# A change to a kernel

A Trainium2 kernel in Tile. Each change is traced through the code before it is run; then its result is given, and at the end why.

## The inputs

From the reference program:

~~~python
kernel_name = 'mk_xattn_seq_d4_seqx_r8_47b00c'
~~~

The reference program's inputs, by name, type and shape:

~~~text
x: float32 [16, 56, 256]
ctx_1024: float32 [16, 1500, 128]
pos_1xS: int32 [1, 56]
mask_BxS2_bk0: bool [16, 1500]
mask_BxS_ik0: int32 [16, 56]
L0_xattn_W_mem: float32 [256, 128]
L0_xattn_W_gate: float32 [256, 512]
L0_xattn_b_gate: float32 [256]
L0_xattn_norm_w: float32 [256]
L1_xattn_ln_q_g: float32 [256]
L1_xattn_ln_q_b: float32 [256]
L1_xattn_Wq: float32 [256, 1024]
L1_xattn_Wkv: float32 [128, 2048]
L1_xattn_Wo: float32 [1024, 256]
L1_xattn_attn_gate: float32 [1]
L1_xattn_ln_ff_g: float32 [256]
L1_xattn_ln_ff_b: float32 [256]
L1_xattn_W1: float32 [256, 1024]
L1_xattn_W2: float32 [1024, 256]
L1_xattn_ff_gate: float32 [1]
L2_xattn_ln_in_w: float32 [256]
L2_xattn_ln_post_attn_w: float32 [256]
L2_xattn_ln_post_cross_w: float32 [256]
L2_xattn_v_qkv: float32 [256, 768]
L2_xattn_l_qkv: float32 [256, 768]
L2_xattn_v_dense: float32 [256, 256]
L2_xattn_l_dense: float32 [256, 256]
L2_xattn_cq_w: float32 [256, 128]
L2_xattn_ckv_w: float32 [128, 256]
L2_xattn_cdense_w: float32 [128, 256]
L2_xattn_v_gate: float32 [256, 688]
L2_xattn_v_up: float32 [256, 688]
L2_xattn_v_down: float32 [688, 256]
L2_xattn_l_gate: float32 [256, 688]
L2_xattn_l_up: float32 [256, 688]
L2_xattn_l_down: float32 [688, 256]
L3_xattn_ln_q_g: float32 [256]
L3_xattn_ln_q_b: float32 [256]
L3_xattn_Wq: float32 [256, 1024]
L3_xattn_Wkv: float32 [128, 2048]
L3_xattn_Wo: float32 [1024, 256]
L3_xattn_attn_gate: float32 [1]
L3_xattn_ln_ff_g: float32 [256]
L3_xattn_ln_ff_b: float32 [256]
L3_xattn_W1: float32 [256, 1024]
L3_xattn_W2: float32 [1024, 256]
L3_xattn_ff_gate: float32 [1]
~~~

## The kernel

This version passes the check below.

~~~python
from contextlib import ExitStack
from functools import partial
import concourse.bass as bass
import concourse.tile as tile
from concourse import mybir
from concourse.masks import make_identity
from concourse._compat import with_exitstack
F32 = mybir.dt.float32
BF16 = mybir.dt.bfloat16
I32 = mybir.dt.int32
U32 = mybir.dt.uint32
U8 = mybir.dt.uint8
AF = mybir.ActivationFunctionType
ALU = mybir.AluOpType
AX = mybir.AxisListType
PSUM = bass.MemoryType.PSUM
B, N, M = 16, 56, 1500
D, DM = 256, 128
G = 4
NG = B // G
T = G * N
NT = G // 2
TP = 2 * N
NC, CP = 12, 125
H = 16
R = H * N
UW = 4 * N
FFI = 1024
I2 = 688
NF2 = 6
BIG = 1.0e30
VEC = {
    n: 2 * i
    for i, n in enumerate(
        [
            "L1_ln_q_g", "L1_ln_q_b", "L1_ln_ff_g", "L1_ln_ff_b",
            "L2_ln_in_w", "L2_ln_post_cross_w", "L2_ln_post_attn_w",
            "L3_ln_q_g", "L3_ln_q_b", "L3_ln_ff_g", "L3_ln_ff_b",
        ]
    )
}
GATE = {"L1_attn": 0, "L1_ff": 1, "L3_attn": 2, "L3_ff": 3}
@with_exitstack
def tile_kernel(ctx: ExitStack, tc: tile.TileContext, a, layers=4, groups=NG):
    nc = tc.nc
    const = ctx.enter_context(tc.tile_pool(name="const", bufs=1))
    wpool = ctx.enter_context(tc.tile_pool(name="w", bufs=4))
    kpool = ctx.enter_context(tc.tile_pool(name="ctxp", bufs=2))
    big = ctx.enter_context(tc.tile_pool(name="big", bufs=2))
    ppool = ctx.enter_context(tc.tile_pool(name="pp", bufs=3))
    spool = ctx.enter_context(tc.tile_pool(name="sums", bufs=2))
    xpool = ctx.enter_context(tc.tile_pool(name="xp", bufs=2))
    small = ctx.enter_context(tc.tile_pool(name="small", bufs=12))
    ps_s = ctx.enter_context(tc.tile_pool(name="ps_s", bufs=3, space=PSUM))
    ps_t = ctx.enter_context(tc.tile_pool(name="ps_t", bufs=1, space=PSUM))
    ps_o = ctx.enter_context(tc.tile_pool(name="ps_o", bufs=2, space=PSUM))
    ps_m = ctx.enter_context(tc.tile_pool(name="ps_m", bufs=2, space=PSUM))
    def psum(pool, tag):
        return pool.tile([128, 512], F32, tag=tag, name=tag)
    def mm():
        return psum(ps_m, "mm")
    def stat(w):
        return small.tile([128, w], F32, tag="stat", name="stat", padded_shape=[128, 16])
    def load_kt(b):
        kt = kpool.tile([DM, M], F32, tag="kt", name="kt")
        nc.sync.dma_start(kt, a["ctxT"][b])
        return kt
    def load_kv(b):
        kv = kpool.tile([CP, NC, DM], F32, tag="kv", name="kv")
        nc.sync.dma_start(kv, a["ctx"][b])
        return kv
    def room(name):
        return ppool.tile([128, NC * UW], F32, tag="x", name=name)
    def load_w(*parts, tag="w", bufs=None):
        w = wpool.tile([128, 2048], F32, tag=tag, bufs=bufs, name=tag)
        got, at = [], 0
        for src, c, f in parts:
            view = w[:, at : at + c * f].rearrange("p (c f) -> p c f", c=c)
            rows = src.shape[0]
            full = rows // 128
            nc.sync.dma_start(
                view[:, :full, :], src[: full * 128, :].rearrange("(c p) f -> p c f", p=128)
            )
            if rows % 128:
                nc.sync.dma_start(view[: rows % 128, full, :], src[full * 128 :, :])
            got.append(view)
            at += c * f
        return got
    xs = []
    for gi in range(groups):
        x = const.tile([TP, NT, D], F32, name=f"x{gi}")
        nc.sync.dma_start(x, a["x"][gi * T : (gi + 1) * T, :].rearrange("(i p) d -> p i d", p=TP))
        xs.append(x)
    ident = const.tile([128, 128], F32, name="ident")
    make_identity(nc, ident)
    hm = const.tile([128, 24], F32, name="hm")
    nc.sync.dma_start(hm, a["head_masks"])
    m_self, m_cross = hm[:, 0:8], hm[:, 8:24]
    causal = const.tile([TP, N], F32, name="causal")
    nc.sync.dma_start(causal, a["causal"])
    vecs = const.tile([128, 22], F32, name="vecs")
    nc.sync.dma_start(vecs, a["vecs"])
    gates = const.tile([128, 4], F32, name="gates")
    nc.sync.dma_start(gates, a["gates"].to_broadcast([128, 4]))
    nc.scalar.activation(gates, gates, AF.Tanh)
    nw_b = const.tile([TP, D], F32, name="nw_b")
    nc.sync.dma_start(nw_b, a["norm_w"].to_broadcast([TP, D]))
    bg_b = const.tile([TP, D], F32, name="bg_b")
    nc.sync.dma_start(bg_b, a["b_gate"].to_broadcast([TP, D]))
    eps5 = const.tile([128, 1], F32, name="eps5")
    nc.vector.memset(eps5, 1e-5)
    eps6 = const.tile([128, 1], F32, name="eps6")
    nc.vector.memset(eps6, 1e-6)
    mask8 = const.tile([CP, B, NC], U8, name="mask8")
    nc.sync.dma_start(mask8, a["mask_k"])
    mcol = const.tile([CP, B, NC], F32, name="mcol")
    nc.vector.tensor_scalar(mcol, mask8, BIG, -BIG, ALU.mult, ALU.add)
    ones = const.tile([CP, 128], F32, name="ones")
    nc.vector.memset(ones, 1.0)
    vm = const.tile([128, B, N], BF16, name="vm")
    nvm = const.tile([128, B, N], BF16, name="nvm")
    tt = room("tt").bitcast(I32)
    nc.sync.dma_start(tt[:, : B * N], a["token_types"].to_broadcast([128, B * N]))
    is1 = room("is1")
    nc.vector.tensor_scalar(is1[:, : B * N], tt[:, : B * N], 1.0, None, ALU.is_equal)
    is1v = is1[:, : B * N].rearrange("p (b n) -> p b n", b=B)
    nc.vector.memset(vm, 0.0)
    nc.vector.tensor_mul(vm[:, :, : N - 1], is1v[:, :, : N - 1], is1v[:, :, 1:])
    nc.vector.tensor_scalar(nvm, vm, -1.0, 1.0, ALU.mult, ALU.add)
    rope = const.tile([TP, 32], F32, name="rope")
    tab = const.tile([N, 33], F32, name="tab")
    nc.sync.dma_start(tab, a["rope_table"])
    posi = const.tile([N, N], I32, name="posi")
    nc.sync.dma_start(posi, a["positions"].to_broadcast([N, N]))
    posf = const.tile([N, N], F32, name="posf")
    nc.vector.tensor_copy(posf, posi)
    wrap = const.tile([N, N], F32, name="wrap")
    nc.vector.tensor_scalar(wrap, posf, 0.0, float(N), ALU.is_lt, ALU.mult)
    nc.vector.tensor_add(posf, posf, wrap)
    nc.vector.tensor_scalar(posf, posf, 0.0, float(N - 1), ALU.max, ALU.min)
    pick = const.tile([N, 2, N], F32, name="pick")
    for i in range(2):
        nc.vector.tensor_scalar(pick[:, i, :], posf, tab[:, 32:33], None, ALU.is_equal)
    rp = mm()
    nc.tensor.matmul(
        rp[:TP, :32], pick.rearrange("p i n -> p (i n)"), tab[:, 0:32], start=True, stop=True
    )
    nc.vector.tensor_copy(rope, rp[:TP, :32])
    def scalar_copy(out, in_, scale=1.0):
        nc.scalar.activation(out, in_, AF.Copy, scale=scale)
    def to_T(xn):
        p = mm()
        for c in range(2):
            for i in range(NT):
                nc.tensor.transpose(
                    p[:, c * T + i * TP : c * T + (i + 1) * TP],
                    xn[:, i, c * 128 : (c + 1) * 128],
                    ident[:TP, :TP],
                )
        return p[:, : 2 * T].rearrange("p (c t) -> p c t", c=2)
    def layernorm_T(x, g, b):
        st = stat(NT * 6)[:TP]
        mv = stat(NT * 2)[:TP]
        for i in range(NT):
            nc.vector.bn_stats(st[:, i * 6 : i * 6 + 6], x[:, i, :])
            nc.vector.bn_aggr(mv[:, i * 2 : i * 2 + 2], st[:, i * 6 : i * 6 + 6])
        rstd = stat(NT)[:TP]
        nc.scalar.activation(
            rstd, mv.rearrange("p (i s) -> p i s", s=2)[:, :, 1], AF.Sqrt, bias=eps5[:TP]
        )
        nc.vector.reciprocal(rstd, rstd)
        xn = xpool.tile([TP, NT, D], F32, tag="xn", name="xn")
        for i in range(NT):
            nc.vector.tensor_scalar(
                xn[:, i, :], x[:, i, :], mv[:, 2 * i : 2 * i + 1], rstd[:, i : i + 1],
                ALU.subtract, ALU.mult,
            )
        p = to_T(xn)
        xT = xpool.tile([128, 2, T], F32, tag="xT", bufs=5, name="xT")
        gc, bc = VEC[g], VEC[b]
        for c in range(2):
            nc.vector.tensor_scalar(
                xT[:, c, :], p[:, c, :], vecs[:, gc + c : gc + c + 1],
                vecs[:, bc + c : bc + c + 1], ALU.mult, ALU.add,
            )
        return xT
    def rms_rstd(x):
        ss = stat(NT)[:TP]
        sq = xpool.tile([TP, NT, D], F32, tag="xn", name="sq")
        for i in range(NT):
            nc.scalar.activation(sq[:, i, :], x[:, i, :], AF.Square, accum_out=ss[:, i : i + 1])
        rstd = stat(NT)[:TP]
        nc.scalar.activation(rstd, ss, AF.Sqrt, bias=eps6[:TP], scale=1.0 / D)
        nc.vector.reciprocal(rstd, rstd)
        return rstd
    def rmsnorm_T(x, w, gi, masked):
        rstd = rms_rstd(x)
        xn = xpool.tile([TP, NT, D], F32, tag="xn", name="xn")
        for i in range(NT):
            nc.vector.tensor_scalar(
                xn[:, i, :], x[:, i, :], rstd[:, i : i + 1], None, ALU.mult
            )
        p = to_T(xn)
        wc = VEC[w]
        if not masked:
            xT = xpool.tile([128, 2, T], F32, tag="xT", bufs=5, name="xT")
            for c in range(2):
                nc.vector.tensor_scalar(
                    xT[:, c, :], p[:, c, :], vecs[:, wc + c : wc + c + 1], None, ALU.mult
                )
            return xT
        out = []
        for m in (vm, nvm):
            xT = xpool.tile([128, 2, T], F32, tag="xT", bufs=5, name="xT")
            mrow = m[:, gi * G : (gi + 1) * G, :].rearrange("p b n -> p (b n)")
            for c in range(2):
                nc.vector.scalar_tensor_tensor(
                    xT[:, c, :], p[:, c, :], vecs[:, wc + c : wc + c + 1], mrow,
                    ALU.mult, ALU.mult,
                )
            out.append(xT)
        return out
    def attend(segs, kvs, out):
        w = UW // len(segs)
        x = room("x")[:CP].rearrange("p (c r) -> p c r", c=NC)
        step = 2 if w == UW else 6
        for i, (q, kt, mask) in enumerate(segs):
            for c0 in range(0, NC, step):
                sc = psum(ps_s, "sc")
                for j in range(step):
                    c = c0 + j
                    nc.tensor.matmul(
                        sc[:CP, j * w : (j + 1) * w], kt[:, c * CP : (c + 1) * CP], q,
                        start=True, stop=True,
                    )
                src = sc[:CP, : step * w].rearrange("p (c r) -> p c r", c=step)
                dst = x[:, c0 : c0 + step, i * w : (i + 1) * w]
                on_dve = (c0 // step) % 3 == 1
                if mask is None:
                    if on_dve:
                        nc.vector.tensor_copy(dst, src)
                    else:
                        scalar_copy(dst, src)
                    continue
                for j in range(step):
                    m = mask[:, c0 + j : c0 + j + 1]
                    if on_dve:
                        nc.vector.tensor_scalar(dst[:, j], src[:, j], m, None, ALU.add)
                    else:
                        nc.scalar.activation(dst[:, j], src[:, j], AF.Identity, bias=m)
        top = spool.tile([CP, 2, UW], F32, tag="top", name="top")
        nc.vector.tensor_tensor(top, x[:, 0:2], x[:, 2:4], ALU.max)
        for c in range(4, NC, 2):
            nc.vector.tensor_tensor(top, top, x[:, c : c + 2], ALU.max)
        nc.vector.tensor_tensor(top[:, 0], top[:, 0], top[:, 1], ALU.max)
        t = psum(ps_t, "t")
        for j in range(2):
            nc.tensor.transpose(
                t[:TP, j * CP : (j + 1) * CP], top[:, 0, j * TP : (j + 1) * TP], ident[:CP, :CP]
            )
        nm = stat(2)[:TP]
        nc.vector.tensor_reduce(
            nm, t[:TP, : 2 * CP].rearrange("p (j k) -> p j k", j=2), AX.X, ALU.max, negate=True
        )
        for j in range(2):
            nc.tensor.transpose(
                t[:CP, 256 + j * TP : 256 + (j + 1) * TP],
                nm[:, j : j + 1].to_broadcast([TP, CP]), ident[:TP, :TP],
            )
        low = spool.tile([CP, UW], F32, tag="low", name="low")
        scalar_copy(low, t[:CP, 256 : 256 + UW])
        for c in range(0, NC, 3):
            part = x[:, c : c + 3]
            nc.gpsimd.tensor_tensor(
                part, part, low.unsqueeze(1).to_broadcast([CP, 3, UW]), ALU.add
            )
            nc.scalar.activation(part, part, AF.Exp)
        total = spool.tile([CP, 2, UW], F32, tag="total", name="total")
        nc.gpsimd.tensor_tensor(total, x[:, 0:2], x[:, 2:4], ALU.add)
        for c in range(4, NC, 2):
            nc.gpsimd.tensor_tensor(total, total, x[:, c : c + 2], ALU.add)
        nc.gpsimd.tensor_tensor(total[:, 0], total[:, 0], total[:, 1], ALU.add)
        o = psum(ps_o, "o")
        last = None
        for i, kv in enumerate(kvs):
            for c in range(NC):
                av = nc.tensor.matmul(
                    o[:, i * w : (i + 1) * w], kv[:, c, :], x[:, c, i * w : (i + 1) * w],
                    start=(c == 0), stop=(c == NC - 1), skip_group_check=True,
                )
                if c == 0:
                    in_order(av, last)
            last = av
        den = nc.tensor.matmul(
            o[:, 256 : 256 + UW], ones, total[:, 0], start=True, stop=True, skip_group_check=True
        )
        in_order(den, last)
        rd = spool.tile([128, UW], F32, tag="rd", name="rd")
        nc.vector.reciprocal(rd, o[:, 256 : 256 + UW])
        nc.vector.tensor_tensor(out, o[:, :UW], rd, ALU.mult)
    def in_order(later, earlier):
        if earlier is not None:
            tc.add_manual_dep(
                later.ins, earlier.ins.name,
                mybir.DependencyInfo(mybir.DependencyClass.NoSync, mybir.DependencyReason.DATA),
                reason="groups of sums in a bank",
            )
    def units(qa, kt, kv, mask, ot):
        for u in range(0, R, UW):
            attend([(qa[:, u : u + UW], kt, mask)], [kv], ot[:, u : u + UW])
    def long_tile(name):
        return big.tile([128, 1920], F32, tag="qT", name=name)
    def pre0(gi):
        x = xs[gi]
        w_mem, w_memT, w_gateT = load_w(
            (a["L0_W_mem"], 2, DM), (a["L0_W_memT"], 1, D), (a["L0_W_gateT"], 4, D)
        )
        w_memT = w_memT[:, 0, :]
        p = to_T(x)
        l0 = long_tile("l0")
        hT = l0[:, : 2 * T].rearrange("p (c t) -> p c t", c=2)
        nc.vector.tensor_copy(hT, p)
        q = mm()
        for c in range(2):
            nc.tensor.matmul(q[:, :T], w_mem[:, c, :], hT[:, c, :], start=(c == 0), stop=(c == 1))
        qT = l0[:, 2 * T : 3 * T]
        scalar_copy(qT, q[:, :T], 1.0 / 16.0)
        return hT, qT, l0[:, 3 * T : 4 * T], w_memT, w_gateT
    def att0(gi, state):
        hT, qT, cT, w_memT, w_gateT = state
        segs = [
            (qT[:, b * N : (b + 1) * N], load_kt(gi * G + b), None) for b in range(G)
        ]
        attend(segs, [load_kv(gi * G + b) for b in range(G)], cT)
    def post0(gi, state):
        x = xs[gi]
        hT, qT, cT, w_memT, w_gateT = state
        mp = mm()
        for c in range(2):
            nc.tensor.matmul(
                mp[:, c * T : (c + 1) * T], w_memT[:, c * 128 : (c + 1) * 128], cT,
                start=True, stop=True,
            )
        mT = xpool.tile([128, 2, T], F32, tag="xT", bufs=5, name="mT")
        scalar_copy(mT, mp[:, : 2 * T].rearrange("p (c t) -> p c t", c=2))
        gp = mm()
        for i in range(NT):
            for f in range(4):
                src = hT if f < 2 else mT
                nc.tensor.matmul(
                    gp[:TP, i * D : (i + 1) * D], src[:, f % 2, i * TP : (i + 1) * TP],
                    w_gateT[:, f, :], start=(f == 0), stop=(f == 3),
                )
        gate = xpool.tile([TP, NT, D], F32, tag="xn", name="gate")
        for i in range(NT):
            nc.vector.tensor_add(gate[:, i, :], gp[:TP, i * D : (i + 1) * D], bg_b)
        nc.scalar.activation(gate, gate, AF.Sigmoid)
        np_ = mm()
        for i in range(NT):
            nc.tensor.matmul(
                np_[:TP, i * D : (i + 1) * D], cT[:, i * TP : (i + 1) * TP], w_memT,
                start=True, stop=True,
            )
        nc.vector.tensor_mul(
            gate, np_[:TP, : NT * D].rearrange("p (i d) -> p i d", i=NT), gate
        )
        nc.vector.tensor_add(x, x, gate)
        rstd = rms_rstd(x)
        for i in range(NT):
            nc.vector.scalar_tensor_tensor(
                x[:, i, :], x[:, i, :], rstd[:, i : i + 1], nw_b, ALU.mult, ALU.mult
            )
    heads_w = {}
    def pre13(name, gi):
        x = xs[gi]
        if name not in heads_w:
            heads_w[name] = load_w(
                (a[name + "_WkT"], 8, DM), (a[name + "_Wv"], 1, H * 64), tag="wl", bufs=1
            )
        (wq,) = load_w((a[name + "_Wq"], 2, H * 64))
        xT = layernorm_T(x, name + "_ln_q_g", name + "_ln_q_b")
        qT = long_tile("qT")[:, : 8 * T].rearrange("p (j t) -> p j t", j=8)
        for j0 in range(0, 8, 2):
            p = mm()
            for j in range(2):
                for c in range(2):
                    nc.tensor.matmul(
                        p[:, j * T : (j + 1) * T],
                        wq[:, c, (j0 + j) * 128 : (j0 + j + 1) * 128], xT[:, c, :],
                        start=(c == 0), stop=(c == 1),
                    )
            scalar_copy(
                qT[:, j0 : j0 + 2, :], p[:, : 2 * T].rearrange("p (j t) -> p j t", j=2), 0.125
            )
        return [qT, absorbed(name, qT, 0)]
    def absorbed(name, qT, pr):
        wkT = heads_w[name][0]
        tok = slice(pr * TP, (pr + 1) * TP)
        qa = big.tile([128, 2, H, N], F32, tag="qa", name="qa")
        for e in range(2):
            for j0 in range(0, 8, 4):
                p = mm()
                for j in range(4):
                    nc.tensor.matmul(
                        p[:, j * TP : (j + 1) * TP],
                        wkT[e * 64 : (e + 1) * 64, j0 + j, :],
                        qT[e * 64 : (e + 1) * 64, j0 + j, tok],
                        start=True, stop=True,
                    )
                for b in range(2):
                    src = p[:, : 4 * TP].rearrange("p (j b n) -> p b j n", b=2, n=N)[:, b]
                    dst = qa[:, b].rearrange("p (j e) n -> p e j n", e=2)[:, e, j0 : j0 + 4]
                    if b:
                        nc.vector.tensor_copy(dst, src)
                    else:
                        scalar_copy(dst, src)
        return qa
    def att13(name, gi, state):
        qT, qa = state
        wv = heads_w[name][1][:, 0, :]
        oT = big.tile([128, 8, T], F32, tag="hT", bufs=3, name="oT")
        for pr in range(NT):
            tok = slice(pr * TP, (pr + 1) * TP)
            after = absorbed(name, qT, pr + 1) if pr + 1 < NT else None
            ot = big.tile([128, 2, H, N], F32, tag="ot", name="ot")
            for b in range(2):
                bi = gi * G + pr * 2 + b
                units(
                    qa[:, b].rearrange("p h n -> p (h n)"), load_kt(bi), load_kv(bi), mcol[:, bi],
                    ot[:, b].rearrange("p h n -> p (h n)"),
                )
            for j0 in range(0, 8, 4):
                p = mm()
                for j in range(4):
                    for e in range(2):
                        h = 2 * (j0 + j) + e
                        nc.tensor.matmul(
                            p[e * 64 : (e + 1) * 64, j * TP : (j + 1) * TP],
                            wv[:, h * 64 : (h + 1) * 64], ot[:, :, h, :],
                            start=True, stop=True,
                        )
                scalar_copy(
                    oT[:, j0 : j0 + 4, tok], p[:, : 4 * TP].rearrange("p (j t) -> p j t", j=4)
                )
            qa = after
        state.append(oT)
    def post13(name, gi, state):
        x = xs[gi]
        oT = state[2]
        gc = GATE[name + "_attn"]
        (wo,) = load_w((a[name + "_Wo"], 8, D))
        p = mm()
        for i in range(NT):
            for j in range(8):
                nc.tensor.matmul(
                    p[:TP, i * D : (i + 1) * D], oT[:, j, i * TP : (i + 1) * TP], wo[:, j, :],
                    start=(j == 0), stop=(j == 7),
                )
        xf = x.rearrange("p i d -> p (i d)")
        nc.vector.scalar_tensor_tensor(
            xf, p[:TP, : NT * D], gates[:TP, gc : gc + 1], xf, ALU.mult, ALU.add
        )
        (w1,) = load_w((a[name + "_W1"], 2, FFI))
        xT = layernorm_T(x, name + "_ln_ff_g", name + "_ln_ff_b")
        hT = big.tile([128, 8, T], F32, tag="hT", bufs=3, name="hT")
        for j0 in range(0, 8, 2):
            p = mm()
            for j in range(2):
                for c in range(2):
                    nc.tensor.matmul(
                        p[:, j * T : (j + 1) * T],
                        w1[:, c, (j0 + j) * 128 : (j0 + j + 1) * 128], xT[:, c, :],
                        start=(c == 0), stop=(c == 1),
                    )
            nc.scalar.activation(
                hT[:, j0 : j0 + 2, :], p[:, : 2 * T].rearrange("p (j t) -> p j t", j=2), AF.Gelu
            )
        (w2,) = load_w((a[name + "_W2"], 8, D))
        p = mm()
        for i in range(NT):
            for j in range(8):
                nc.tensor.matmul(
                    p[:TP, i * D : (i + 1) * D], hT[:, j, i * TP : (i + 1) * TP], w2[:, j, :],
                    start=(j == 0), stop=(j == 7),
                )
        nc.vector.scalar_tensor_tensor(
            xf, p[:TP, : NT * D], gates[:TP, gc + 1 : gc + 2], xf, ALU.mult, ALU.add
        )
    def self_attention(qT, kT, vb, b, cT):
        tok = slice(b * N, (b + 1) * N)
        sp = psum(ps_s, "sc")
        tmp = room("tmp")
        qblk = tmp[:, :R].rearrange("p (c h n) -> p c h n", c=2, h=8)
        for c in range(2):
            nc.vector.tensor_tensor(
                qblk[:, c], qT[:, c, tok].unsqueeze(1).to_broadcast([128, 8, N]),
                m_self.unsqueeze(2).to_broadcast([128, 8, N]), ALU.mult,
            )
            for j in range(4):
                at = (c * 4 + j) * N
                nc.tensor.matmul(
                    sp[:TP, at : at + N],
                    qblk[:, c, 2 * j : 2 * j + 2, :].rearrange("p h n -> p (h n)"),
                    kT[:, c, tok], start=True, stop=True,
                )
        s = tmp[:TP, R : R + 8 * N].rearrange("p (j k) -> p j k", j=8)
        nc.vector.tensor_tensor(
            s, sp[:TP, : 8 * N].rearrange("p (j k) -> p j k", j=8),
            causal.unsqueeze(1).to_broadcast([TP, 8, N]), ALU.add,
        )
        mx = stat(8)[:TP]
        nc.vector.tensor_reduce(mx, s, AX.X, ALU.max)
        nc.vector.tensor_tensor(s, s, mx.unsqueeze(2).to_broadcast([TP, 8, N]), ALU.subtract)
        nc.scalar.activation(s, s, AF.Exp)
        den = stat(8)[:TP]
        nc.vector.tensor_reduce(den, s, AX.X, ALU.add)
        nc.vector.reciprocal(den, den)
        nc.vector.tensor_tensor(s, s, den.unsqueeze(2).to_broadcast([TP, 8, N]), ALU.mult)
        pt = tmp[:N, R + 8 * N : 2 * R + 8 * N].rearrange("p (c r) -> p c r", c=2)
        for c in range(2):
            t = psum(ps_s, "sc")
            for j in range(4):
                nc.tensor.transpose(
                    t[:N, j * TP : (j + 1) * TP], s[:, c * 4 + j, :], ident[:TP, :TP]
                )
            scalar_copy(pt[:, c, :], t[:N, : 4 * TP])
            o = mm()
            nc.tensor.matmul(
                o[:, : 8 * N], vb[:, c * 128 : (c + 1) * 128], pt[:, c, :], start=True, stop=True
            )
            own_heads(o[:, : 8 * N], m_self, 8, tmp[:, 2 * R + 8 * N :], cT[:, c, tok])
    def own_heads(o, m, nh, own, out):
        own = own.rearrange("p (h n) -> p h n", h=nh)
        nc.vector.tensor_tensor(
            own, o.rearrange("p (h n) -> p h n", h=nh),
            m.unsqueeze(2).to_broadcast([128, nh, N]), ALU.mult,
        )
        nc.vector.tensor_reduce(out, own.rearrange("p h n -> p n h"), AX.X, ALU.add)
    def pre2(gi):
        x = xs[gi]
        xf = x.rearrange("p i d -> p (i d)")
        (wqv,) = load_w((a["L2_v_qkv"], 2, 3 * D))
        (wql,) = load_w((a["L2_l_qkv"], 2, 3 * D))
        vd, ld, cqw, ckT, cv, cd = load_w(
            (a["L2_v_dense"], 2, D), (a["L2_l_dense"], 2, D), (a["L2_cq_w"], 2, DM),
            (a["L2_ckT"], 1, DM), (a["L2_cv"], 1, DM), (a["L2_cdense_w"], 1, D),
        )
        xe = rmsnorm_T(x, "L2_ln_in_w", gi, True)
        experts = [(xe[0], wqv, 0), (xe[0], wqv, 1), (xe[1], wql, 0), (xe[1], wql, 1)]
        l2 = long_tile("l2")
        qkT = l2[:, : 4 * T].rearrange("p (c t) -> p c t", c=4)
        for i in range(NT):
            p = mm()
            for n, (xT, w, c) in enumerate(experts):
                nc.tensor.matmul(
                    p[:TP, :512], xT[:, c, i * TP : (i + 1) * TP], w[:, c, 0:512],
                    start=(n == 0), stop=(n == 3),
                )
            pv = p[:TP, :512].rearrange("p (h d) -> p h d", d=16)
            qk = room("qk")[:TP, :1024].rearrange("p (s h d) -> p s h d", s=2, d=16)
            def tabl(lo, hi):
                return rope[:, lo:hi].unsqueeze(1).to_broadcast([TP, 32, hi - lo])
            nc.vector.tensor_tensor(qk[:, 0], pv, tabl(0, 16), ALU.mult)
            nc.vector.tensor_tensor(qk[:, 1, :, 0:8], pv[:, :, 8:16], tabl(16, 24), ALU.mult)
            nc.vector.tensor_tensor(qk[:, 1, :, 8:16], pv[:, :, 0:8], tabl(24, 32), ALU.mult)
            nc.vector.tensor_add(qk[:, 0], qk[:, 0], qk[:, 1])
            flat = qk[:, 0].rearrange("p h d -> p (h d)")
            t = psum(ps_s, "sc")
            for c in range(4):
                nc.tensor.transpose(
                    t[:, c * TP : (c + 1) * TP], flat[:, c * 128 : (c + 1) * 128], ident[:TP, :TP]
                )
            tv = t[:, : 4 * TP].rearrange("p (c n) -> p c n", c=4)
            scalar_copy(qkT[:, 0:2, i * TP : (i + 1) * TP], tv[:, 0:2, :], 0.25)
            nc.vector.tensor_copy(qkT[:, 2:4, i * TP : (i + 1) * TP], tv[:, 2:4, :])
        v = l2[:N, 4 * T : 4 * T + G * D].rearrange("p (b d) -> p b d", b=G)
        for b0 in range(0, G, 2):
            p = mm()
            for b in range(2):
                tok = slice((b0 + b) * N, (b0 + b + 1) * N)
                for n, (xT, w, c) in enumerate(experts):
                    nc.tensor.matmul(
                        p[:N, b * D : (b + 1) * D], xT[:, c, tok], w[:, c, 512:768],
                        start=(n == 0), stop=(n == 3),
                    )
            scalar_copy(v[:, b0 : b0 + 2, :], p[:N, : 2 * D].rearrange("p (b d) -> p b d", b=2))
        cT = xpool.tile([128, 2, T], F32, tag="xT", bufs=5, name="cT")
        for b in range(G):
            self_attention(qkT[:, 0:2, :], qkT[:, 2:4, :], v[:, b, :], b, cT)
        ce = long_tile("ce")[:, : 4 * T].rearrange("p (n c t) -> p n c t", n=2, c=2)
        for n, m in enumerate((vm, nvm)):
            mrow = m[:, gi * G : (gi + 1) * G, :].rearrange("p b n -> p (b n)")
            nc.vector.tensor_tensor(
                ce[:, n], cT, mrow.unsqueeze(1).to_broadcast([128, 2, T]), ALU.mult
            )
        p = mm()
        for i in range(NT):
            for n in range(2):
                for c in range(2):
                    nc.tensor.matmul(
                        p[:TP, i * D : (i + 1) * D], ce[:, n, c, i * TP : (i + 1) * TP],
                        (vd, ld)[n][:, c, :], start=(n + c == 0), stop=(n + c == 2),
                    )
        nc.vector.tensor_add(xf, xf, p[:TP, : NT * D])
        xT = rmsnorm_T(x, "L2_ln_post_cross_w", gi, False)
        p = mm()
        for c in range(2):
            nc.tensor.matmul(p[:, :T], cqw[:, c, :], xT[:, c, :], start=(c == 0), stop=(c == 1))
        cq = xpool.tile([128, 2, T], F32, tag="cq", bufs=2, name="cq")
        scalar_copy(cq[:, 0, :], p[:, :T], 8.0 ** -0.5)
        return cq, ckT, cv, cd
    def att2(gi, state):
        x = xs[gi]
        xf = x.rearrange("p i d -> p (i d)")
        cq, ckT, cv, cd = state
        ccT = cq[:, 1, :]
        for b in range(G):
            tok = slice(b * N, (b + 1) * N)
            qblk = room("cqblk")[:, :R]
            nc.vector.tensor_tensor(
                qblk.rearrange("p (h n) -> p h n", h=H),
                cq[:, 0, tok].unsqueeze(1).to_broadcast([128, H, N]),
                m_cross.unsqueeze(2).to_broadcast([128, H, N]), ALU.mult,
            )
            qo = big.tile([128, 2, R], F32, tag="qa", name="qo")
            for hf in range(2):
                half = slice(hf * (R // 2), (hf + 1) * (R // 2))
                p = mm()
                nc.tensor.matmul(p[:, : R // 2], ckT[:, 0, :], qblk[:, half], start=True, stop=True)
                scalar_copy(qo[:, 0, half], p[:, : R // 2])
            bi = gi * G + b
            units(qo[:, 0, :], load_kt(bi), load_kv(bi), None, qo[:, 1, :])
            own = room("cown")[:, :R].rearrange("p (h n) -> p h n", h=H)
            for hf in range(2):
                p = mm()
                nc.tensor.matmul(
                    p[:, : R // 2], cv[:, 0, :], qo[:, 1, hf * (R // 2) : (hf + 1) * (R // 2)],
                    start=True, stop=True,
                )
                nc.vector.tensor_tensor(
                    own[:, hf * 8 : (hf + 1) * 8, :],
                    p[:, : R // 2].rearrange("p (h n) -> p h n", h=8),
                    m_cross[:, hf * 8 : (hf + 1) * 8].unsqueeze(2).to_broadcast([128, 8, N]),
                    ALU.mult,
                )
            nc.vector.tensor_reduce(ccT[:, tok], own.rearrange("p h n -> p n h"), AX.X, ALU.add)
        p = mm()
        for i in range(NT):
            nc.tensor.matmul(
                p[:TP, i * D : (i + 1) * D], ccT[:, i * TP : (i + 1) * TP], cd[:, 0, :],
                start=True, stop=True,
            )
        nc.vector.tensor_add(xf, xf, p[:TP, : NT * D])
    def post2(gi, state):
        x = xs[gi]
        xf = x.rearrange("p i d -> p (i d)")
        xe = rmsnorm_T(x, "L2_ln_post_attn_w", gi, True)
        hs, downs = [], []
        for n, e in enumerate("vl"):
            (wg,) = load_w((a[f"L2_{e}_gate"], 2, I2))
            (wu,) = load_w((a[f"L2_{e}_up"], 2, I2))
            hT = big.tile([128, 8, T], F32, tag="hT", bufs=3, name="h2T")
            for f in range(NF2):
                cols = slice(f * 128, min(I2, (f + 1) * 128))
                w = cols.stop - cols.start
                p = mm()
                for k, wt in enumerate((wg, wu)):
                    for c in range(2):
                        nc.tensor.matmul(
                            p[:w, k * T : (k + 1) * T], wt[:, c, cols], xe[n][:, c, :],
                            start=(c == 0), stop=(c == 1),
                        )
                nc.scalar.activation(hT[:w, f, :], p[:w, :T], AF.Silu)
                nc.vector.tensor_tensor(hT[:w, f, :], p[:w, T : 2 * T], hT[:w, f, :], ALU.mult)
            hs.append(hT)
            downs.append(load_w((a[f"L2_{e}_down"], NF2, D))[0])
        p = mm()
        for i in range(NT):
            for n in range(2):
                for f in range(NF2):
                    w = min(128, I2 - f * 128)
                    nc.tensor.matmul(
                        p[:TP, i * D : (i + 1) * D], hs[n][:w, f, i * TP : (i + 1) * TP],
                        downs[n][:w, f, :],
                        start=(n + f == 0), stop=(n == 1 and f == NF2 - 1),
                    )
        nc.vector.tensor_add(xf, xf, p[:TP, : NT * D])
    parts = [(pre0, att0, post0)]
    for name in ("L1", "L3"):
        parts.append(tuple(partial(f, name) for f in (pre13, att13, post13)))
    parts.insert(2, (pre2, att2, post2))
    items = [(*parts[l], gi) for l in range(layers) for gi in range(groups)]
    states = {0: items[0][0](items[0][3])}
    for k in range(len(items) + 1):
        if k:
            _, _, post, gi = items[k - 1]
            post(gi, states.pop(k - 1))
            if k > len(items) - groups:
                nc.sync.dma_start(
                    a["out"][gi * T : (gi + 1) * T, :].rearrange("(i p) d -> p i d", p=TP), xs[gi]
                )
        if k + 1 < len(items):
            states[k + 1] = items[k + 1][0](items[k + 1][3])
        if k < len(items):
            _, att, _, gi = items[k]
            att(gi, states[k])
def constants():
    import numpy as np
    p = np.arange(128)
    head_masks = np.concatenate(
        [p[:, None] // 16 == np.arange(8), p[:, None] // 8 == np.arange(16)], axis=1
    ).astype(np.float32)
    t = np.arange(N)
    causal = np.where(t[:, None] >= t[None, :], 0.0, -BIG).astype(np.float32)
    inv = np.float32(1.0) / np.float32(10000.0) ** (np.arange(0, 16, 2, dtype=np.float32) / np.float32(16))
    freqs = np.outer(t.astype(np.float32), inv).astype(np.float32)
    c, s = np.cos(freqs), np.sin(freqs)
    table = np.concatenate([c, c, -s, s, t[:, None]], axis=1).astype(np.float32)
    return {"head_masks": head_masks, "causal": np.concatenate([causal, causal]), "rope_table": table}
def layout(i):
    import numpy as np
    i = {k: np.asarray(v) for k, v in i.items()}
    c = i["ctx_1024"]
    out = {
        "x": i["x"].reshape(B * N, D),
        "ctx": c.reshape(B, NC, CP, DM).transpose(0, 2, 1, 3),
        "ctxT": c.transpose(0, 2, 1),
        "mask_k": np.ascontiguousarray(i["mask_BxS2_bk0"]).view(np.uint8).reshape(B, NC, CP).transpose(2, 0, 1),
        "token_types": i["mask_BxS_ik0"].reshape(1, B * N),
        "positions": i["pos_1xS"],
        "norm_w": i["L0_xattn_norm_w"].reshape(1, D),
        "b_gate": i["L0_xattn_b_gate"].reshape(1, D),
        "L0_W_mem": i["L0_xattn_W_mem"],
        "L0_W_memT": i["L0_xattn_W_mem"].T,
        "L0_W_gateT": i["L0_xattn_W_gate"].T,
        "vecs": np.concatenate(
            [i[n[:2] + "_xattn" + n[2:]].reshape(2, 128) for n in VEC]
        ).T,
        "gates": np.concatenate(
            [i[n[:2] + "_xattn" + n[2:] + "_gate"] for n in GATE]
        ).reshape(1, 4),
        "L2_ckT": i["L2_xattn_ckv_w"][:, :128].T,
        "L2_cv": i["L2_xattn_ckv_w"][:, 128:],
    }
    for l in ("L1", "L3"):
        for w in ("Wq", "Wo", "W1", "W2"):
            out[f"{l}_{w}"] = i[f"{l}_xattn_{w}"]
        out[f"{l}_WkT"] = i[f"{l}_xattn_Wkv"][:, : H * 64].T
        out[f"{l}_Wv"] = i[f"{l}_xattn_Wkv"][:, H * 64 :]
    for w in (
        "v_qkv", "l_qkv", "v_dense", "l_dense", "cq_w", "cdense_w",
        "v_gate", "v_up", "v_down", "l_gate", "l_up", "l_down",
    ):
        out[f"L2_{w}"] = i[f"L2_xattn_{w}"]
    out.update(constants())
    return {k: np.ascontiguousarray(v) for k, v in out.items()}
def kernel(**inputs):
    import concourse.bacc as _bacc
    import concourse.tile as _tile
    from concourse.bass_utils import run_bass_kernel_spmd as _run
    nc = _bacc.Bacc("TRN2", target_bir_lowering=False, num_devices=1)
    arrays, args = {}, {}
    for name, v in layout(inputs).items():
        arrays[f"in_{name}"] = v
        args[name] = nc.dram_tensor(
            f"in_{name}", v.shape, mybir.dt.from_np(v.dtype), kind="ExternalInput"
        ).ap()
    args["out"] = nc.dram_tensor("out_x", (B * N, D), F32, kind="ExternalOutput").ap()
    with _tile.TileContext(nc) as tc:
        tile_kernel(tc, args)
    r = _run(nc, [arrays], core_ids=[0])
    return r.results[0]["out_x"].reshape(B, N, D)
~~~

## The check

Each version is built for the chip and then run in the instruction-level simulator with its race detector on. The run must end, and the outputs must be finite and agree with the reference within bounds. A version can fail by a data race, a semaphore race, a deadlock, NaN or inf, wrong values, a read of memory that it has not written, or a refusal by the build. The simulator fills memory that was never written with NaN and refuses most reads of bytes that still belong to an earlier tile. Tile gives a tile its slot at its first write; tiles of one tag take their slots in the order in which the code first writes them, while other ready work may be reordered; a deadlock over slots is found when the kernel is built. The race detector takes semaphore waits and drains, with what follows from them, as order. Queue order serves between TensorE's matmuls and transposes, except in the row-tile case below; on another engine it does not order a compute instruction's write after an earlier compute instruction's read, whatever the distance. It also counts as data races, when nothing orders them, two engines on one PSUM bank and 32-partition quadrant, reads included; two matmuls from different row tiles of one tiling mode into one bank and quadrant; and two Pool instructions in which different Q7 cores both read or both write the same 16 partitions, the cores being counted from each operand's start partition. A wait on an engine's compute instruction covers its earlier compute instructions. Most reads of SBUF or PSUM bytes last written under another tensor's name are refused, padding included.

## Change 1, to the kernel above

~~~diff
--- before.py
+++ after.py
@@ -220,11 +220,20 @@
                 )
             out.append(xT)
         return out
+    put_off = []
+    def settle():
+        while put_off:
+            put_off.pop(0)()
     def attend(segs, kvs, out):
+        x, total, w = weights(segs)
+        settle()
+        put_off.append(partial(weighted_sums, x, total, w, kvs, out))
+    def weights(segs):
         w = UW // len(segs)
         x = room("x")[:CP].rearrange("p (c r) -> p c r", c=NC)
         step = 2 if w == UW else 6
         for i, (q, kt, mask) in enumerate(segs):
+            kt = kt()
             for c0 in range(0, NC, step):
                 sc = psum(ps_s, "sc")
                 for j in range(step):
@@ -280,9 +289,12 @@
         for c in range(4, NC, 2):
             nc.gpsimd.tensor_tensor(total, total, x[:, c : c + 2], ALU.add)
         nc.gpsimd.tensor_tensor(total[:, 0], total[:, 0], total[:, 1], ALU.add)
+        return x, total, w
+    def weighted_sums(x, total, w, kvs, out):
         o = psum(ps_o, "o")
         last = None
         for i, kv in enumerate(kvs):
+            kv = kv()
             for c in range(NC):
                 av = nc.tensor.matmul(
                     o[:, i * w : (i + 1) * w], kv[:, c, :], x[:, c, i * w : (i + 1) * w],
@@ -307,7 +319,9 @@
             )
     def units(qa, kt, kv, mask, ot):
         for u in range(0, R, UW):
-            attend([(qa[:, u : u + UW], kt, mask)], [kv], ot[:, u : u + UW])
+            attend([(qa[:, u : u + UW], lambda: kt, mask)], [lambda: kv], ot[:, u : u + UW])
+    def afterwards(f):
+        put_off.append(f)
     def long_tile(name):
         return big.tile([128, 1920], F32, tag="qT", name=name)
     def pre0(gi):
@@ -329,9 +343,10 @@
     def att0(gi, state):
         hT, qT, cT, w_memT, w_gateT = state
         segs = [
-            (qT[:, b * N : (b + 1) * N], load_kt(gi * G + b), None) for b in range(G)
+            (qT[:, b * N : (b + 1) * N], partial(load_kt, gi * G + b), None) for b in range(G)
         ]
-        attend(segs, [load_kv(gi * G + b) for b in range(G)], cT)
+        attend(segs, [partial(load_kv, gi * G + b) for b in range(G)], cT)
+        settle()
     def post0(gi, state):
         x = xs[gi]
         hT, qT, cT, w_memT, w_gateT = state
@@ -429,21 +444,22 @@
                     qa[:, b].rearrange("p h n -> p (h n)"), load_kt(bi), load_kv(bi), mcol[:, bi],
                     ot[:, b].rearrange("p h n -> p (h n)"),
                 )
-            for j0 in range(0, 8, 4):
-                p = mm()
-                for j in range(4):
-                    for e in range(2):
-                        h = 2 * (j0 + j) + e
-                        nc.tensor.matmul(
-                            p[e * 64 : (e + 1) * 64, j * TP : (j + 1) * TP],
-                            wv[:, h * 64 : (h + 1) * 64], ot[:, :, h, :],
-                            start=True, stop=True,
-                        )
-                scalar_copy(
-                    oT[:, j0 : j0 + 4, tok], p[:, : 4 * TP].rearrange("p (j t) -> p j t", j=4)
-                )
+            afterwards(partial(values, wv, ot, oT[:, :, tok]))
             qa = after
+        settle()
         state.append(oT)
+    def values(wv, ot, oT):
+        for j0 in range(0, 8, 4):
+            p = mm()
+            for j in range(4):
+                for e in range(2):
+                    h = 2 * (j0 + j) + e
+                    nc.tensor.matmul(
+                        p[e * 64 : (e + 1) * 64, j * TP : (j + 1) * TP],
+                        wv[:, h * 64 : (h + 1) * 64], ot[:, :, h, :],
+                        start=True, stop=True,
+                    )
+            scalar_copy(oT[:, j0 : j0 + 4], p[:, : 4 * TP].rearrange("p (j t) -> p j t", j=4))
     def post13(name, gi, state):
         x = xs[gi]
         oT = state[2]
@@ -609,6 +625,21 @@
         cq = xpool.tile([128, 2, T], F32, tag="cq", bufs=2, name="cq")
         scalar_copy(cq[:, 0, :], p[:, :T], 8.0 ** -0.5)
         return cq, ckT, cv, cd
+    def own_values(cv, sums, out):
+        own = room("cown")[:, :R].rearrange("p (h n) -> p h n", h=H)
+        for hf in range(2):
+            p = mm()
+            nc.tensor.matmul(
+                p[:, : R // 2], cv, sums[:, hf * (R // 2) : (hf + 1) * (R // 2)],
+                start=True, stop=True,
+            )
+            nc.vector.tensor_tensor(
+                own[:, hf * 8 : (hf + 1) * 8, :],
+                p[:, : R // 2].rearrange("p (h n) -> p h n", h=8),
+                m_cross[:, hf * 8 : (hf + 1) * 8].unsqueeze(2).to_broadcast([128, 8, N]),
+                ALU.mult,
+            )
+        nc.vector.tensor_reduce(out, own.rearrange("p h n -> p n h"), AX.X, ALU.add)
     def att2(gi, state):
         x = xs[gi]
         xf = x.rearrange("p i d -> p (i d)")
@@ -622,28 +653,17 @@
                 cq[:, 0, tok].unsqueeze(1).to_broadcast([128, H, N]),
                 m_cross.unsqueeze(2).to_broadcast([128, H, N]), ALU.mult,
             )
-            qo = big.tile([128, 2, R], F32, tag="qa", name="qo")
+            qo = big.tile([128, 2, R], F32, tag="qa", name="qo")[:, 0, :]
             for hf in range(2):
                 half = slice(hf * (R // 2), (hf + 1) * (R // 2))
                 p = mm()
                 nc.tensor.matmul(p[:, : R // 2], ckT[:, 0, :], qblk[:, half], start=True, stop=True)
-                scalar_copy(qo[:, 0, half], p[:, : R // 2])
+                scalar_copy(qo[:, half], p[:, : R // 2])
             bi = gi * G + b
-            units(qo[:, 0, :], load_kt(bi), load_kv(bi), None, qo[:, 1, :])
-            own = room("cown")[:, :R].rearrange("p (h n) -> p h n", h=H)
-            for hf in range(2):
-                p = mm()
-                nc.tensor.matmul(
-                    p[:, : R // 2], cv[:, 0, :], qo[:, 1, hf * (R // 2) : (hf + 1) * (R // 2)],
-                    start=True, stop=True,
-                )
-                nc.vector.tensor_tensor(
-                    own[:, hf * 8 : (hf + 1) * 8, :],
-                    p[:, : R // 2].rearrange("p (h n) -> p h n", h=8),
-                    m_cross[:, hf * 8 : (hf + 1) * 8].unsqueeze(2).to_broadcast([128, 8, N]),
-                    ALU.mult,
-                )
-            nc.vector.tensor_reduce(ccT[:, tok], own.rearrange("p h n -> p n h"), AX.X, ALU.add)
+            sums = big.tile([128, 2, R], F32, tag="ot", name="sums")[:, 0, :]
+            units(qo, load_kt(bi), load_kv(bi), None, sums)
+            afterwards(partial(own_values, cv[:, 0, :], sums, ccT[:, tok]))
+        settle()
         p = mm()
         for i in range(NT):
             nc.tensor.matmul(
~~~

### Trace

1. The diff, in order.
   - `attend` now calls `weights(segs)`, then `settle()`, then appends `weighted_sums` to the list `put_off`. Tags involved: `x` (3 slots), `top`, `low`, `total` and `rd` (2 each), `sc` (3 banks), `t` (1), `o` (2).
   - `weights` calls `kt()` per segment, and `weighted_sums` calls `kv()` per item. `units` wraps ready tiles in lambdas.
   - `afterwards` appends to the same list.
   - `att0` passes partials of the loaders and settles at its end.
   - `att13` defers its `wv` products into `values`, which writes a view `oT[:, :, tok]`.
   - `own_values` takes over the tail of `att2`. `qo` keeps tag `qa`, first half only; `sums` is a new tile of tag `ot`.

2. Does each deferred call hold the right objects? `lambda: kt` closes over the parameter of one `units` call, which nothing in `units` rebinds. `weights` rebinds its own loop variable with `kt = kt()`, once per segment tuple. `partial(load_kt, gi * G + b)` binds the number at creation. `partial(values, wv, ot, oT[:, :, tok])` and `partial(own_values, cv[:, 0, :], sums, ccT[:, tok])` bind values before the next trip. No late binding is left.

3. Order of the list, by hand for `att13`, NT = 2, four units per batch (R/UW = 896/224), eight per pair.
   - Unit 0: weights 0, settle finds nothing, append sums 0.
   - Unit 1: weights 1, settle emits sums 0, append sums 1.
   - Unit 7: weights 7, sums 6 emitted, sums 7 appended; then `values` of pair 0 is appended.
   - Pair 1, unit 0: weights 8, then sums 7, then `values(0)`, then sums 8 appended.
   - End: `settle()` emits sums 15 and `values(1)`, then `state.append(oT)`.

   So all 224-column stripes of `ot` are traced before `values` reads `ot[:, :, h, :]`, and `post13` reads `oT` after both. Tile sees those as ordinary write-then-read dependencies.

4. Slots of tags `x` and `total`. First writes run x0, x1, x2 and so on; x(i) is read last by sums i, traced after weights i+1 and before weights i+2. At most two stay needed in program order. `total` has exactly two slots: total(i+2) takes the slot of total(i), whose last reader, the `den` matmul of sums i, is already traced. The added lifetime fits.

5. Could `att2` run out of `x` slots, with `cqblk` and `cown` in the same tag? First writes around a batch boundary: x2, x3, cqblk', x0', cown, x1'. With x2 and x3 held, cqblk' takes the third slot, freed by sums 1. x0' takes that of x2, since sums 2 were emitted in unit 3. `cown` comes after sums 3 inside `settle`, when x3 is no longer needed, nor is cqblk', whose readers are the two `ckT` matmuls; so `cown` and x1' each find a slot. Last batch: the final `settle` emits sums 3 and `own_values`, with only x3 live. Each wait is on work traced earlier, so no cycle forms here.

6. Tag `qa`, two slots. In `att13` of group g, slots are held by qa(g, pair 0) and by qa(g+1) from `pre13`; `absorbed(name, qT, pr + 1)` wants a third before the units of pair 0 are traced. Can the deferral close a loop through the `mm` banks? The blocked copies hold both `mm` banks until qa(g, 0) is released. Its readers are the score matmuls of units 0 to 7. Those need `sc`, `x`, `t`, `total`, and the sums 0 to 6 between them need `o`, `rd`, `kv`, `ot`. None uses `mm`. `values(0)` does, but it follows unit 8's weights and no unit of pair 0 waits on it. So the readers finish, the slot frees, `absorbed` goes on, then `values(0)` gets banks in tag order.

7. `qa` in `att2` of the last group, where `pre13` of L3 holds one slot. qo(b+1) takes the slot of qo(b), now read only by the scores; the last reader is weights 3 of b, traced before. The `mm` banks waiting for those copies are not needed by these scores. Good: the move of sums out of `qo` shortens that lifetime.

8. Tag `ot`. In `att13` ot(1) is first written by sums 8, after `values(0)`; two slots suffice. In `att2` sums(b+1) is first written after `own_values(b)`. The tile has the same shape `[128, 2, R]` as the tag, so SBUF does not grow. The half `[:, 1]` of both `qo` and `sums` is never written; is it read? `own_values` reads columns 0 to 447 and 448 to 895 of `[:, 0, :]`, all written by four stripes of 224. `units` reads `qo[:, u : u + UW]`, written by two halves of 448. No unwritten byte is read.

9. Tags `kt` and `kv`, two slots each. Third batch: kv2 needs kv0, whose last reader, sums 3, is emitted during unit 4 of the second batch, before that load. kt2 needs kt0, read in weights 0 to 3. In `att0` kt2 is loaded after the scores of segment 0, kt3 after segment 1. `weighted_sums` loads kv0 to kv3 each before its 12 matmuls; kv2 waits for the first 12. No load sits ahead of the work that frees its slot.

10. PSUM. The `o` tile carries four stripes of 56 in `att0` or one of 224, then `den` in columns 256 to 479. `first_mm` clears bits over a whole bank and quadrants, as the Trainium skill's PSUM page states, so in an `o` tile, where the first matmul of each group sets `start`, a later group must start after an earlier one ends. `in_order` still ties each `c == 0` matmul and `den` to `last` within one `o` tile. Two pending sums use different banks. Pools stay 3 + 1 + 2 + 2 = 8 banks. `values` writes column halves with full 128-row operands, so it brings no row tiles of its own.

11. Operand legality: `values` copies `p` as `[128, 4, 112]` into `oT[:, j0 : j0 + 4]` of a `[128, 8, 112]` view; the shapes agree. In `own_values` the contraction is 128 rows and the output 448 fp32 columns, inside one bank. Pool instructions on `x` and `total` are unchanged and touch no PSUM; their readers on TensorE and ScalarE are tracked as tile dependencies.

12. Does deferred work leak across layers? Every `att` function ends in `settle()` before its results are used: `cT` before `post0`, `oT` before `post13`, `ccT` before the `cd` matmul. `pre` and `post` thus always meet an empty list.

13. Forecast: no fault was found. The riskiest access is `absorbed` waiting for a third `qa` slot with both `mm` banks held; it closes because `values` is put off behind the scores and the scores take no `mm` bank. The remaining doubt is the build's own reordering over slots.

Verdict before the run: it passes the check (chance of passing: 89 in 100).

### Result

The version passed the check. It also gave the right result on a Trainium2 chip.

## Why change 1 passed

A near version deadlocked:

~~~text
DeadlockException: Deadlock detected!
Tile w_13831 (needed by I-13832, InstDMACopy from kernel.py::81) is waiting for a slot of tag 'w' (without tag= or offset=, a tile's tag is its name) of pool 'w' (bufs=4); all of that tag's slots are held by w_10738, w_13781, w_13783, w_13828.
Tile kt_13427 (needed by I-13428, InstDMACopy from kernel.py::66) is waiting for a slot of tag 'kt' (without tag= or offset=, a tile's tag is its name) of pool 'ctxp' (bufs=2); all of that tag's slots are held by kt_12801, kt_13114.
Tile qo_12794 (needed by I-12797, InstActivation from kernel.py::150) is waiting for a slot of tag 'qa' of pool 'big' (bufs=2); all of that tag's slots are held by qa_12475, qo_12506.
[cut]
~~~

From that version to this one (the hunks that bear on the fault; 4 others are left out):

~~~diff
--- before.py
+++ after.py
@@ -652,13 +654,14 @@
                 m_cross.unsqueeze(2).to_broadcast([128, H, N]), ALU.mult,
             )
-            qo = big.tile([128, 2, R], F32, tag="qa", name="qo")
+            qo = big.tile([128, 2, R], F32, tag="qa", name="qo")[:, 0, :]
             for hf in range(2):
                 half = slice(hf * (R // 2), (hf + 1) * (R // 2))
                 p = mm()
                 nc.tensor.matmul(p[:, : R // 2], ckT[:, 0, :], qblk[:, half], start=True, stop=True)
-                scalar_copy(qo[:, 0, half], p[:, : R // 2])
+                scalar_copy(qo[:, half], p[:, : R // 2])
             bi = gi * G + b
-            units(qo[:, 0, :], load_kt(bi), load_kv(bi), None, qo[:, 1, :])
-            afterwards(partial(own_values, cv[:, 0, :], qo[:, 1, :], ccT[:, tok]))
+            sums = big.tile([128, 2, R], F32, tag="ot", name="sums")[:, 0, :]
+            units(qo, load_kt(bi), load_kv(bi), None, sums)
+            afterwards(partial(own_values, cv[:, 0, :], sums, ccT[:, tok]))
         settle()
         p = mm()
~~~

The riskiest place is tag `qa` in `att2`, with 2 slots. In the last group, `pre13` of L3 is traced before that `att2`, so its qa already holds one slot and every `qo` must pass through the other.

This version stores the sums in another tile, `sums = big.tile([128, 2, R], F32, tag="ot", name="sums")[:, 0, :]`. The last reader of `qo` is then the batch's fourth `weights` call, traced before the next `qo` is written.

The near version handed `qo[:, 1, :]` to the deferred `own_values`. That call is emitted by `settle()` only after `weights` of the next batch's first unit, which reads the next `qo`. Its message names this: `qo_12794` waits for `qa`, held by `qa_12475` and `qo_12506`. `own_values` likely could not run early: its `mm` tiles come behind the two of the next `qo`, whose copies were blocked, and its `cown` comes behind the next x of tag `x`. The rule is the check's: tiles of one tag are first written in code order. The `kt` and `w` entries are likely consequences.

The kernel before change 1 also kept sums in `qo`, but finished own heads within the same trip. In tag `ot`, `own_values` is emitted before the next `sums` is first written.

The trace in hindsight. Step 7 decided it: it places a `pre13` qa in one slot and shows that `qo` is now read only by the scores. Step 8 completes it, with the next `sums` first written after `own_values`. Step 5 covers the order of tag `x`. Step 13 ranks the wait of `absorbed` in `att13` above the `qo` wait where the near version stopped, but both are closed in the trace. The result settles step 13's doubt about the build's reordering over slots for this version.

To carry over. When the last read of a tile is put off past the start of the next trip, count that tag's slots together with any tile an earlier-traced stage holds, and check that the put-off read does not stand, in any tag's order, behind work that needs the next tile.
